# A change to a kernel

A Trainium2 kernel in raw Bass. Each change is traced through the code before it is run; then its result is given, and at the end why.

## The inputs

From the reference program:

~~~python
kernel_name = 'mk_decoder_postln_d1_seqx_r4_98a34b'
~~~

The reference program's inputs, by name, type and shape:

~~~text
x: float32 [4, 512, 256]
ctx_1024: float32 [4, 512, 256]
L0_attn_w_in: float32 [128, 256]
L0_attn_w_out: float32 [256, 128]
L0_attn_w_gate: float32 [256, 256]
L0_attn_b_gate: float32 [256]
L0_attn_log_decay: float32 [64]
L0_attn_frequency: float32 [64]
L0_attn_coupling: float32 [4, 16, 16]
L0_attn_w_mlp1: float32 [1024, 256]
L0_attn_b_mlp1: float32 [1024]
L0_attn_w_mlp2: float32 [256, 1024]
L0_attn_b_mlp2: float32 [256]
L0_attn_ln1_g: float32 [256]
L0_attn_ln1_b: float32 [256]
L0_attn_ln2_g: float32 [256]
L0_attn_ln2_b: float32 [256]
L0_xattn_wq_w: float32 [256, 256]
L0_xattn_wq_b: float32 [256]
L0_xattn_wk_w: float32 [256, 256]
L0_xattn_wk_b: float32 [256]
L0_xattn_wv_w: float32 [256, 256]
L0_xattn_wv_b: float32 [256]
L0_xattn_wo_w: float32 [256, 256]
L0_xattn_wo_b: float32 [256]
L0_ffn_Wr: float32 [48, 256]
L0_ffn_W1: float32 [48, 4, 256, 256]
L0_ffn_b1: float32 [48, 4, 256]
L0_ffn_W2: float32 [48, 4, 256, 64]
L0_ffn_b2: float32 [48, 4, 64]
~~~

## The kernel

This version passes the check below. Parts that the changes do not touch are left out, as marked.

~~~python
from contextlib import ExitStack
import numpy as np
import concourse.bass as bass
from concourse import mybir
F32 = mybir.dt.float32
BF16 = mybir.dt.bfloat16
U32 = mybir.dt.uint32
I32 = mybir.dt.int32
ALU = mybir.AluOpType
ACT = mybir.ActivationFunctionType
AX = mybir.AxisListType
P = 128
B, T, D = 4, 512, 256
TT = T // P
KT = D // P
NK = 64
C = 64
NCH = T // C
CH, CK = 4, 16
MLP = 1024
MT = MLP // P
NH, HD = 16, 16
GH = 4
NG = NH // GH
NPC = 3
NPR = 6
SK = NPR * HD
SX = SK + NPC
K_RUNS = ((0, 1, 3), (0, 1, 2), (0, 1, 1))
Q_RUNS = ((0, 0, 3), (1, 0, 2), (2, 0, 1))
NRD = len(K_RUNS) + len(Q_RUNS)
VW = 32
E, S = 48, 4
M2 = 256
KO = D // S
CAP = int(1.5 * B * T / E)
NP = E // 2
RING = 6
W1C = 2 * KT * S * M2
W2C = 2 * S * (M2 // P) * KO
ARENA = 21120
EPS = 1e-5
NEG = -3.0e38
SHARED = [[(0,), (1,), (2,), (3,)], [(0,), (1,), (2,), (3,)], [(0, 1), (2, 3)], [(0, 1, 2, 3)]]
FIRST = [0, 4, 8, 10]
NSH = 11
SHARED_Q = SHARED[::-1]
TILES_OF = [(0, 1), (2,), (3,), ()]
CUTS = [(2, 3), (2, 3), (0, 4), (0, 0)]
def _cut(tiles, cuts):
    banks = [(i, n, heads) for i in tiles
             for n, heads in enumerate(SHARED_Q[i], sum(len(q) for q in SHARED_Q[:i]))]
    return banks[:cuts[0]], banks[cuts[0]:cuts[1]], banks[cuts[1]:]
SCORED = [_cut(tiles, cuts) for tiles, cuts in zip(TILES_OF, CUTS)]
PREPARE = {
# ... lines 56 to 61 left out
ENTER = {
    (0, 0): ([], [], [("value", 1)]),
}
FINISH = {
    (0, 0): ([], [("heads", 0)], []),
    (0, 1): ([("heads", 1)], [("output", 0)], [("output", 1), ("stats", 0)]),
    (0, 2): ([], [], [("norm", 0)]),
    (0, 3): ([], [], [("turn", 0), ("turn", 1), ("logits", 0)]),
}
HIDDEN = (4, 5, 0, 1)
TWO_PI_HI = 6.28125
TWO_PI_LO = 2 * np.pi - 6.28125
ROUND = 12582912.0
V_G1, V_B1, V_G2, V_B2, V_BM, V_DEC, V_FRQ, V_K, V_Q = 0, 2, 4, 6, 8, 16, 17, 18, 20
VCOLS = 22
R_GATE, R_M2, R_V, R_O = (256 * n for n in range(4))
RCOLS = 4 * 256
class Signal:
    def __init__(self, sem, per, unit=1):
        self.s, self.per, self.unit = sem, per, unit
    def now(self, b, k):
        return (b * self.per + (self.per + k)) * self.unit
    def before(self, b, k):
        return (b * self.per + k) * self.unit
def build(nc, x, ctx_in, w_in, w_gate, w_out, coupling, w_mlp1, w_mlp2, w_q, w_kv, w_o, w_r,
          vecs, rows, b1, b2, experts, out):
    x2_rows = nc.dram_tensor("x2_rows", (B * T, D), F32, kind="Internal").ap()
    sums = nc.dram_tensor("sums", (2 * B * T, D), F32, kind="Internal").ap()
    pieces = nc.dram_tensor("pieces", (2, NPC, KT, P, T), BF16, kind="Internal").ap()
    stack = ExitStack()
    with stack:
        def sb(name, shape, dt=F32):
            return stack.enter_context(nc.sbuf_tensor(name, shape, dt))
        def sem(name):
            return stack.enter_context(nc.semaphore(name))
        def signal(name, per, unit=1):
            return Signal(sem(name), per, unit)
        PS = stack.enter_context(nc.psum_tensor("PS", [P, 8 * 512], F32))
        def bank(n, k=1):
            return PS[:, n * 512:(n + k) * 512]
        X = sb("X", [P, B * TT, D])
        Y = sb("Y", [P, B * TT, D])
        A = sb("arena", [P, ARENA])
# ... lines 105 to 120 left out
        causal = sb("causal", [P, P], BF16)
        Mx = sb("Mx", [P, 2, TT, GH])
        Mr = sb("Mr", [P, TT, GH])
        nst = sb("nst", [P, 2, TT, GH, NPC], BF16)
        zrow = sb("zrow", [P, D])
        rden = sb("rden", [P, TT, GH])
        used = [0]
        def carve(n):
            a = used[0]
            used[0] += n
            assert used[0] <= ARENA, used
            return A[:, a:a + n]
# ... lines 133 to 143 left out
        decay = carve(T)
        rot = carve(T)
        rot2 = carve(T)
        ysc = carve(T)
# ... lines 148 to 156 left out
        mag = carve(1)
        xn1 = carve(TT * D).rearrange("p (t n) -> p t n", t=TT)
        used[0] = 0
        KTs = carve(NH * T // 2).bitcast(BF16).rearrange("p (h n) -> p h n", h=NH)
        QTs = carve(NH * T // 2).bitcast(BF16).rearrange("p (h n) -> p h n", h=NH)
        pbs = carve(2 * GH * T)
        pb = [pbs[:, n * GH * T:(n + 1) * GH * T].rearrange("p (h n) -> p h n", h=GH)
              for n in range(2)]
        oTs = carve(T)
# ... lines 166 to 213 left out
        HB = x_flat[:, 0:1024]
# ... lines 215 to 219 left out
        def reuse():
            m, a = free.pop(0)
            return m[:, a:a + D]
# ... lines 223 to 243 left out
        wc_mm = sem("wc_mm")
        x_in = signal("x_in", 1, 16)
        ln1 = signal("ln1", 2 * TT + TT)
        rs1 = signal("rs1", 2)
        xt1 = signal("xt1", 1)
        xe1 = signal("xe1", 2)
        beta = signal("beta", 2)
# ... lines 251 to 262 left out
        silu = signal("silu", MT)
        m2 = signal("m2", 1)
        ln3 = signal("ln3", 1 + 3 * TT)
        rs3 = signal("rs3", 2)
# ... lines 267 to 279 left out
        kq_in = [signal(f"kq_in{g}", NRD, 16) for g in range(NG)]
        ones = sem("ones")
        vpr = signal("vpr", 2)
        vev = signal("vev", 2)
# ... lines 284 to 334 left out
        stored = sem("stored")
        vset = sem("vset")
        pool_held = sem("pool_held")
        dve_held = sem("dve_held")
        offs = sem("offs")
        SHIFTED, CHOSEN, TOPK = 36, 42, 47
        CONSTS, SETUP = 11, 19
# ... lines 342 to 347 left out
        def wide(ap, n):
            return ap.unsqueeze(1).to_broadcast([ap.shape[0], n, ap.shape[1]])
        spare_banks = [5, 7]
        def spare(k):
            return bank(spare_banks[k % 2])
        def slots(b, do, first=False, last=False):
            for g in ([0] if first else range(1, NG) if last else [1, 2, 3, 0]):
                c = b + 1 if g == 0 and not first else b
                prev = None if first else (c, g - 1) if g > 0 else (b, NG - 1)
                then = None if last and g == NG - 1 else (c, g + 1) if g + 1 < NG else (c + 1, 0)
                for j in range(TT):
                    tables = []
                    if not first and not last:
                        tables.append((PREPARE, b + 1))
                        tables.append((FINISH, b))
                    if g == 0:
                        tables.append((ENTER, c))
                    steps = [], [], []
                    for table, batch in tables:
                        for n, names in enumerate(table.get((g, j), steps[:0])):
                            steps[n].extend((name, batch, k) for name, k in names)
                    do(c, g, j, prev, then, *steps)
        def all_steps(table):
            return [step for lists in table.values() for names in lists for step in names]
# ... lines 372 to 376 left out
        def _(sp):
            sp.sem_inc(x_in.s, 16)
            sp.dma_start(X[:, 0:TT, :], x_v[0]).then_inc(x_in.s, 16)
            sp.dma_start(wi_s, w_in.rearrange("(k p) n -> p k n", p=P)).then_inc(w_in_s, 16)
            sp.dma_start(wg_s, w_gate.rearrange("(k p) n -> p k n", p=P)).then_inc(w_gate_s, 16)
            sp.dma_start(wm1_s, w_mlp1.rearrange("(k p) n -> p k n", p=P)).then_inc(w_mlp, 16)
            sp.dma_start(wm2_s, w_mlp2.rearrange("(k p) n -> p k n", p=P)).then_inc(w_mlp, 16)
            with sp.Fori(1, B) as b:
                sp.wait_ge(x_in.s, x_in.before(b, 1))
                sp.dma_start(X[:, bass.ts(b, TT), :], x_v[b]).then_inc(x_in.s, 16)
            sp.dma_start(row[:, R_M2:RCOLS], rows[:, R_M2:].to_broadcast([P, RCOLS - R_M2]))\
                .then_inc(rows_in, 16)
# ... lines 389 to 391 left out
            sp.dma_start(wr_s[:], w_r.rearrange("(k p) n -> p k n", p=P)).then_inc(w_att, 16)
            sp.wait_ge(x_in.s, x_in.now(B - 1, 1))
            sp.wait_ge(rows_in, 16)
            sp.wait_ge(w_mlp, 32)
            sp.wait_ge(w_att, 64)
            def weights(u, p, first=True, second=True):
                if first:
                    sp.dma_start(slot[u][:, 0:W1C], experts[p][:, 0:W1C])\
                        .then_inc(w1_ring[u].s, 16)
                if second:
                    sp.dma_start(slot[u][:, W1C:], experts[p][:, W1C:])\
                        .then_inc(w2_ring[u].s, 16)
# ... lines 404 to 415 left out
            def context_in(b):
                sp.wait_ge(vpr.s, vpr.before(b, 2))
                sp.dma_start(cT, ctx_v[b]).then_inc(c_in.s, 16)
            def tokens_in(b):
                sp.wait_ge(xtp.s, xtp.before(b, KT))
                sp.dma_start(xs, X[:, bass.ts(b, TT), :]).then_inc(xs_in.s, 16)
            def split_out(b):
                for g in kq_in:
                    sp.wait_ge(g.s, g.before(b, NRD))
                sp.wait_ge(ksd.s, ksd.now(b, KT + 1))
                sp.dma_start(pieces_v[0], kp).then_inc(k_out.s, 16)
                sp.wait_ge(qsd.s, qsd.now(b, KT + 1))
                sp.dma_start(pieces_v[1], qp).then_inc(q_out.s, 16)
            def group_in(b, g):
# ... lines 430 to 432 left out
                sp.wait_ge(stm.s, stm.before(b, (g + 1) * NSH))
                heads = slice(GH * g, GH * g + GH)
                at = GH * (g % 2)
                for n, (dst, runs) in enumerate(((KTs, K_RUNS), (QTs, Q_RUNS))):
                    first = 0
                    for c, step, count in runs:
                        part = pieces[n, c:c + (count if step else 1), g // 2]\
                            .rearrange("c (d h) t -> c d h t", d=HD)[:, :, at:at + GH, :]\
                            .rearrange("c d h t -> c d (h t)")
                        if not step:
                            part = part.to_broadcast([count, HD, GH * T])
                        sp.dma_start(dst[first:first + HD * count, heads, :]
                                     .rearrange("p h t -> p (h t)"), part).then_inc(kq_in[g].s, 16)
                        first += HD * count
            def outputs(b):
                sp.wait_ge(ln4.s, ln4.now(b, 2 + 3 * TT))
                sp.dma_start(x2_v[b], x2b).then_inc(x2o.s, 16)
                sp.dma_start(sums_v[0, b], x2b).then_inc(x2o.s, 16)
# ... lines 451 to 455 left out
            tokens_in(1)
            sp.wait_ge(m2.s, m2.now(B - 1, 1))
            for g in range(NG):
                group_in(0, g)
            context_in(1)
            def relay(b, more=True):
                split_out(b + 1)
                group_in(b + 1, 0)
                if more:
                    tokens_in(b + 2)
                for g in range(1, NG):
                    group_in(b + 1, g)
                if more:
                    context_in(b + 2)
                    outputs(b)
# ... lines 471 to 489 left out
            def refill(r, ring):
                for u in ring:
                    sp.wait_ge(h1m.s, h1m.now((r - 1) * RING + u, 2))
                    weights(u, r * RING + u, second=False)
                    sp.wait_ge(y2m.s, y2m.now((r - 1) * RING + u, 1))
                    weights(u, r * RING + u, first=False)
                    sp.dma_start(b2_s[u], b2[r * RING + u]).then_inc(b_ring[u].s, 16)
# ... lines 497 to 511 left out
        def _(pool):
            for g in (rs1, yrot, res, rs2, rs3):
                pool.sem_inc(g.s, g.per)
            step = [0]
            def const(ins):
                step[0] += 1
                ins.then_inc(consts, 1)
            def settle():
                pool.wait_ge(consts, step[0])
# ... lines 521 to 535 left out
            const(pool.memset(decay.rearrange("p (n c) -> p n c", c=C)[:, :, C - 1:C], 0.0))
            def root(norm, rs, b, k):
                pool.wait_ge(norm.s, norm.now(b, k))
                pool.sem_inc(pool_held, 1)
                pool.tensor_scalar(ve[:], mv[:, :, 1], EPS, None, ALU.add).then_inc(rs.s, 1)
                pool.wait_ge(rs.s, rs.now(b, 1))
                pool.tensor_tensor(rstd[:], ve[:], mhalf[:], ALU.pow).then_inc(rs.s, 1)
            def rotated(b):
                pool.wait_ge(rots.s, rots.now(b, 5))
                pool.wait_ge(hmm.s, hmm.before(b, 1))
                y3 = ysc.rearrange("p (n c) -> p n c", c=C)
                pool.tensor_tensor(yc.rearrange("p (n c) -> p n c", c=C), y3,
                                   wide(cos_t[:], NCH), ALU.mult).then_inc(yrot.s, 1)
                pool.tensor_tensor(ys.rearrange("p (n c) -> p n c", c=C), y3,
                                   wide(sin_t[:], NCH), ALU.mult).then_inc(yrot.s, 1)
            def ahead(b):
                xb, yb = X[:, bass.ts(b, TT), :], Y[:, bass.ts(b, TT), :]
                pool.wait_ge(ln2.s, ln2.now(b, 3 * TT))
                pool.sem_inc(pool_held, 1)
                pool.tensor_tensor(xb, xb, yb, ALU.add).then_inc(res.s, 1)
                pool.wait_ge(res.s, res.now(b, 2))
                pool.wait_ge(rows_in, 16)
                pool.sem_inc(pool_held, 1)
                pool.tensor_tensor(xb, xb, wide(row[:, R_M2:R_M2 + D], TT), ALU.add)\
                    .then_inc(res.s, 1)
            def recurrence(b, then=True):
                rotated(b)
                if then:
                    root(ln1, rs1, b + 1, 2 * TT)
                root(ln2, rs2, b, 2 * TT)
                ahead(b)
            root(ln1, rs1, 0, 2 * TT)
            recurrence(0)
            with pool.Fori(0, B - 2) as b:
                recurrence(b + 1)
                root(ln3, rs3, b, 1 + 2 * TT)
            recurrence(B - 1, then=False)
            root(ln3, rs3, B - 2, 1 + 2 * TT)
            pool.wait_ge(hmm.s, hmm.now(B - 1, 1))
            pool.memset(Vb, 0.0).then_inc(vset, 1)
            pool.wait_ge(vset, 1)
            pool.memset(Vb[:, :, :, HD:HD + 1], 1.0).then_inc(vset, 1)
            root(ln3, rs3, B - 1, 1 + 2 * TT)
            pool.wait_ge(rs3.s, rs3.now(B - 1, 2))
            for g in (xob, msk, rs4):
                pool.sem_inc(g.s, g.per)
            def with_bias(b):
                xb = X[:, bass.ts(b, TT), :]
                pool.wait_ge(xs_in.s, xs_in.now(b, 1))
                pool.sem_inc(pool_held, 1)
                pool.tensor_tensor(xb, xb, wide(row[:, R_O:R_O + D], TT), ALU.add)\
                    .then_inc(xob.s, 1)
            def pool_slot(b, g, j, prev, then, *steps):
                pool.wait_ge(exq.s, exq.now(b, g * NSH + FIRST[j] + len(SHARED[j])))
                pool.sem_inc(pool_held, 1)
                pool.affine_select(out=pb[j % 2][:, :, 0:P], in_=pb[j % 2][:, :, 0:P],
                                   compare_op=ALU.is_ge, fill=0.0, base=0,
                                   pattern=[[0, GH], [1, P]], channel_multiplier=-1)\
                    .then_inc(msk.s, 1)
                for name, c, k in steps[0] + steps[1] + steps[2]:
                    if name == "value" and k == 0:
                        with_bias(c)
                    elif name == "stats":
                        root(ln4, rs4, c, 2 + 2 * TT)
            pool.wait_ge(m2.s, m2.now(B - 1, 1))
            for g in range(NG):
                pool.memset(KTs[SK:SX, GH * g:GH * g + GH, :], 1.0).then_inc(ones, 1)
            pool.wait_ge(ones, NG)
            with_bias(0)
            slots(0, pool_slot, first=True)
            with pool.Fori(0, B - 1) as b:
                slots(b, pool_slot)
            slots(B - 1, pool_slot, last=True)
            root(ln4, rs4, B - 1, 2 + 2 * TT)
            for g in (gix, six, added):
                pool.sem_inc(g.s, g.per * g.unit)
            pool.wait_ge(lge.s, lge.now(B - 1, 1))
            pool.wait_ge(xtp.s, xtp.now(B - 1, KT))
            pool.memset(off[0:64, :], 0.0).then_inc(offs, 1)
            pool.memset(off[64:P, :], float(B * T)).then_inc(offs, 1)
            pool.memset(pair_of, 0.0).then_inc(offs, 1)
            pool.wait_ge(offs, 3)
            pool.affine_select(out=pair_of, in_=pair_of, compare_op=ALU.not_equal, fill=1.0, base=0,
                               pattern=[[-1, 2], [0, CAP]], channel_multiplier=1).then_inc(offs, 1)
            pool.wait_ge(topk, TOPK)
            pool.wait_ge(zsum, 16)
            pool.wait_ge(x2o.s, x2o.now(B - 1, 2))
            def gather(p, u, again=False):
                if again:
                    pool.wait_ge(xgt.s, xgt.now(p - RING, 1))
                    pool.sem_inc(pool_held, 1)
                pool.tensor_copy(gidx[u], icol[:, bass.ds(p, 1)]).then_inc(gix.s, 1)
                pool.wait_ge(gix.s, gix.now(p, 1))
                pool.sem_inc(pool_held, 1)
                pool.indirect_dma_start(
                    xg[u], None, x2_rows,
                    bass.IndirectOffsetOnAxis(ap=gidx[u], axis=0)).then_inc(gathered[u], 16)
            def rows_of(p, u):
                pool.tensor_copy(sidx[u % RING], jcol[:, bass.ds(p, 1)]).then_inc(six.s, 1)
            def scatter(p, u):
                pool.wait_ge(six.s, six.now(p, 1))
                pool.sem_inc(pool_held, 1)
                pool.wait_ge(yws.s, p + 3)
                pool.sem_inc(pool_held, 1)
                pool.indirect_dma_start(
                    sums, bass.IndirectOffsetOnAxis(ap=sidx[u % RING], axis=0), ye[u % RING], None,
                    compute_op=ALU.add).then_inc(scattered, 16)
            def after_addition(p):
                pool.wait_ge(scattered, (p + 1) * 16)
                pool.sem_inc(added.s, 1)
# ... lines 646 to 667 left out
                    .then_inc(froot, 1)
                pool.wait_ge(froot, 4 * b + 2)
                pool.tensor_tensor(fshift[:, tiles], fmv[:, tiles, 0], frstd[:, tiles], ALU.mult)\
                    .then_inc(froot, 1)
                pool.wait_ge(froot, 4 * b + 3)
                pool.tensor_scalar(fshift[:, tiles], fshift[:, tiles], -1.0, None, ALU.mult)\
                    .then_inc(froot, 1)
        @block.vector
        def _(dve):
            for g in (ln1, rots, gpre, hgs, ln2, ln3):
                dve.sem_inc(g.s, g.per)
            step = [0]
            def link(ins):
                step[0] += 1
                ins.then_inc(setup, 1)
                dve.wait_ge(setup, step[0])
            def statistics(sig, src, first, b, k):
                tile = lambda t: src[:, first + t, :]
                dve.sem_inc(dve_held, 1)
                for t in range(TT):
                    dve.bn_stats(stats[:, t, :], tile(t)).then_inc(sig.s, 1)
                dve.wait_ge(sig.s, sig.now(b, k + TT))
                dve.sem_inc(dve_held, 1)
                for t in range(TT):
                    dve.bn_aggr(mv[:, t, :], stats[:, t, :]).then_inc(sig.s, 1)
            def norm(sig, rs, src, dst, first, b, before=None):
                tile = lambda t: src[:, first + t, :]
                dve.wait_ge(rs.s, rs.now(b, 2))
                if before is not None:
                    dve.wait_ge(*before)
                for t in range(TT):
                    dve.tensor_scalar(dst(t), tile(t),
                                      mv[:, t, 0:1], rstd[:, t:t + 1],
                                      ALU.subtract, ALU.mult).then_inc(sig.s, 1)
            def ln_in(b):
                dve.wait_ge(x_in.s, x_in.now(b, 1))
                statistics(ln1, X, b * TT, b, 0)
                norm(ln1, rs1, X, lambda t: xn1[:, t, :], b * TT, b, (xt1.s, xt1.before(b, 1)))
            dve.wait_ge(consts, CONSTS)
            dve.wait_ge(w_vec, 16)
            link(dve.tensor_copy(ph, ph_i))
            link(dve.tensor_scalar(ph, ph, vec[:, V_FRQ:V_FRQ + 1], None, ALU.mult))
            for turn, dst in ((0.0, rot[:, 0:C]), (0.25, rot[:, C:2 * C])):
                link(dve.tensor_scalar(ph_n, ph, float(1 / (2 * np.pi)), turn, ALU.mult, ALU.add))
                link(dve.tensor_scalar(ph_n, ph_n, ROUND, None, ALU.add))
                link(dve.tensor_scalar(ph_n, ph_n, ROUND, None, ALU.subtract))
                link(dve.scalar_tensor_tensor(ph_m, ph_n, -TWO_PI_HI, ph, ALU.mult, ALU.add))
                link(dve.scalar_tensor_tensor(ph_m, ph_n, -TWO_PI_LO, ph_m, ALU.mult, ALU.add))
                link(dve.tensor_scalar(ph_m, ph_m, 2 * np.pi * turn, 3.1415925, ALU.add, ALU.min))
                link(dve.tensor_scalar(dst, ph_m, -3.1415925, None, ALU.max))
            ln_in(0)
            dve.wait_ge(trig, 3)
            link(dve.tensor_scalar(decay, decay, mag, None, ALU.mult))
            link(dve.tensor_scalar(sin_t[0:NK, :], sin_t[0:NK, :], -1.0, None, ALU.mult))
            dve.wait_ge(wc_mm, 1)
            link(dve.tensor_copy(wc_s, bank(0).rearrange("p (k n) -> p k n", k=2)))
            assert step[0] == SETUP, step
            def rotate(b):
                ps0 = bank(2).rearrange("p (n c) -> p n c", c=C)
                ps1 = bank(3).rearrange("p (n c) -> p n c", c=C)
                dve.wait_ge(beta.s, beta.now(b, 1))
                dve.tensor_tensor(rot.rearrange("p (n c) -> p n c", c=C), ps0,
                                  wide(cos_t[:], NCH), ALU.mult).then_inc(rots.s, 1)
                dve.tensor_tensor(rot2.rearrange("p (n c) -> p n c", c=C), ps1,
                                  wide(sin_t[:], NCH), ALU.mult).then_inc(rots.s, 1)
                dve.wait_ge(rots.s, rots.now(b, 2))
                dve.tensor_tensor(rot, rot, rot2, ALU.add).then_inc(rots.s, 1)
                dve.wait_ge(rots.s, rots.now(b, 3))
                dve.wait_ge(yrot.s, yrot.before(b, 2))
                dve.tensor_tensor_scan(ysc[:, ::-1], decay[:, ::-1], rot[:, ::-1], 0.0,
                                       ALU.mult, ALU.add).then_inc(rots.s, 1)
                dve.wait_ge(rots.s, rots.now(b, 4))
                first = ysc.rearrange("p (n c) -> p n c", c=C)[:, 1:, 0]
                dve.tensor_tensor(first, first, ps0[:, :NCH - 1, C - 1], ALU.add)\
                    .then_inc(rots.s, 1)
            def gate_in(b):
                dve.wait_ge(beta.s, beta.now(b, 2))
                dve.wait_ge(w_gate_s, 32)
                dve.wait_ge(hgs.s, hgs.before(b, 1))
                dve.tensor_tensor(gz, bank(6, 2).rearrange("p (t n) -> p t n", t=TT),
                                  wide(row[:, R_GATE:R_GATE + D], TT), ALU.add)\
                    .then_inc(gpre.s, 1)
            def gate_out(b):
                dve.wait_ge(gact.s, gact.now(b, 1))
                dve.wait_ge(hmm.s, hmm.now(b, 1))
                dve.tensor_tensor(hg, bank(2, 2).rearrange("p (t n) -> p t n", t=TT), gz,
                                  ALU.mult).then_inc(hgs.s, 1)
            def residual(b):
                dve.wait_ge(hgs.s, hgs.now(b, 1))
                dve.tensor_tensor(Y[:, bass.ts(b, TT), :], X[:, bass.ts(b, TT), :], hg,
                                  ALU.add).then_inc(res.s, 1)
            def ln_mid(b):
                dve.wait_ge(res.s, res.now(b, 1))
                statistics(ln2, Y, b * TT, b, 0)
                norm(ln2, rs2, Y, lambda t: xn[:, t, :], b * TT, b, (xt2.s, xt2.before(b, 1)))
            def ln_out(b):
                dve.wait_ge(res.s, res.now(b, 3))
                dve.wait_ge(m2.s, m2.now(b, 1))
                xb = X[:, bass.ts(b, TT), :]
                dve.tensor_tensor(xb, bank(6, 2).rearrange("p (t n) -> p t n", t=TT), xb,
                                  ALU.add).then_inc(ln3.s, 1)
            def ln_out_norm(b):
                dve.wait_ge(ln3.s, ln3.now(b, 1))
                statistics(ln3, X, b * TT, b, 1)
                norm(ln3, rs3, X, lambda t: X[:, b * TT + t, :], b * TT, b)
            def recurrence(b, then=True):
                rotate(b)
                gate_in(b)
                if then:
                    ln_in(b + 1)
                gate_out(b)
                residual(b)
                ln_mid(b)
# ... lines 781 to 792 left out
            def rest(read, done, parts, left, bias):
                def step(b, m):
                    dve.wait_ge(read.s, read.now(b, m + 1))
                    dve.wait_ge(done.s, done.before(b, KT + 1))
                    dve.scalar_tensor_tensor(left[:, m, :], spare(m), vec[:, bias + m:bias + m + 1],
                                             parts[:, 0, m, :], ALU.add, ALU.subtract)\
                        .then_inc(done.s, 1)
                return step
            def last_piece(read, done, parts, left):
                def step(b, k):
                    dve.wait_ge(read.s, read.now(b, KT + 1))
                    dve.wait_ge(done.s, done.now(b, KT))
                    dve.tensor_tensor(parts[:, 2], left, parts[:, 1], ALU.subtract)\
                        .then_inc(done.s, 1)
                return step
            def dve_value(b, m):
                dve.wait_ge(vpr.s, vpr.now(b, m + 1))
                dve.wait_ge(vset, 2)
                dve.wait_ge(pvs.s, pvs.before(b, 2 * TT * (m + 1)))
                bias = row[:, R_V + P * m:R_V + P * m + P].rearrange("p (h d) -> p h d", d=HD)
                for t in range(TT):
                    ins = dve.tensor_tensor(Vb[:, t, 8 * m:8 * m + 8, 0:HD],
                                            spare(m)[:, t * P:(t + 1) * P]
                                            .rearrange("p (h d) -> p h d", d=HD), bias, ALU.add)
                ins.then_inc(vev.s, 1)
            def maxima(group, banks):
                for i, u, heads in banks:
                    b, g = group
                    w = (i + 1) * P
                    if u == 0:
                        dve.wait_ge(mneg.s, mneg.now(b, 4 * (g - 1)) if g >= 2
                                    else mneg.before(b, 4 * (NG + g - 1)))
                    dve.wait_ge(smm.s, smm.now(b, g * NSH + u + 1))
                    dve.tensor_reduce(Mx[:, g % 2, i, heads[0]:heads[-1] + 1],
                                      bank((g * NSH + u) % 2)[:, 0:len(heads) * w]
                                      .rearrange("p (h n) -> p h n", h=len(heads)),
                                      AX.X, ALU.max).then_inc(mxs.s, 1)
# ... lines 830 to 843 left out
            def divide(b, g):
                o = spare(1).rearrange("p (t h v) -> p t h v", t=TT, h=GH)
                dve.wait_ge(otp.s, otp.now(b, g + 1))
                if g == 0:
                    dve.wait_ge(o2t.s, o2t.before(b, KT))
                dve.reciprocal(rden[:], o[:, :, :, HD]).then_inc(odv.s, 1)
                dve.wait_ge(odv.s, odv.now(b, 2 * g + 1))
                dve.tensor_tensor(
                    otok[:, :, g * GH * HD:(g + 1) * GH * HD]
                    .rearrange("p t (h v) -> p t h v", h=GH), o[:, :, :, 0:HD],
                    rden[:].unsqueeze(3).to_broadcast([P, TT, GH, HD]), ALU.mult)\
                    .then_inc(odv.s, 1)
            def dve_output(b, m):
                dve.wait_ge(omm.s, omm.now(b, m + 1))
                dve.wait_ge(xob.s, xob.now(b, 1))
                dve.wait_ge(x2o.s, x2o.before(b, 2))
                dve.wait_ge(x2t.s, x2t.before(b, KT))
                dve.tensor_tensor(x2b[:, 2 * m:2 * m + 2, :],
                                  spare(m).rearrange("p (t n) -> p t n", t=2),
                                  X[:, bass.ds(b * TT + 2 * m, 2), :], ALU.add).then_inc(ln4.s, 1)
            def dve_stats(b, k):
                dve.wait_ge(ln4.s, ln4.now(b, 2))
                statistics(ln4, x2b, 0, b, 2)
            def dve_norm(b, k):
                norm(ln4, rs4, x2b, lambda t: x2b[:, t, :], 0, b)
            dve_steps = {"key": rest(ksa, ksd, kp, kr, V_K), "query": rest(qsa, qsd, qp, qr, V_Q),
                         "value": dve_value, "split_k": last_piece(ksa, ksd, kp, kr),
                         "split_q": last_piece(qsa, qsd, qp, qr), "output": dve_output,
                         "stats": dve_stats, "norm": dve_norm}
            def dve_do(steps):
                for name, c, k in steps:
                    if name in dve_steps:
                        dve_steps[name](c, k)
            def dve_slot(b, g, j, prev, then, *steps):
                shares = SCORED[j] if then is not None else ([], [], [])
                maxima(then, shares[0])
                if j == 0 and prev is not None:
                    divide(*prev)
                dve_do(steps[0])
                maxima(then, shares[1])
                dve_do(steps[1])
                maxima(then, shares[2])
                if j == 2 and then is not None:
                    negate(*then)
                dve_do(steps[2])
# ... lines 889 to 906 left out
            def then(ins):
                steps[0] += 1
                ins.then_inc(topk, 1)
                dve.wait_ge(topk, steps[0])
# ... lines 911 to 952 left out
            def second_half(p):
                dve.wait_ge(h1m.s, h1m.now(p, 2))
                dve.wait_ge(htm.s, htm.before(p, 2))
                dve.tensor_copy(HB[:, 512:1024], bank(2)).then_inc(hed.s, 1)
            def hidden_bias(p):
                for a in range(2):
                    dve.wait_ge(htm.s, htm.now(p, a + 1))
                    if a == 0:
                        dve.wait_ge(y2m.s, y2m.before(p, 1))
                    dve.tensor_tensor(
                        hb[:, a * 512:(a + 1) * 512].rearrange("p (c n) -> p c n", c=8),
                        bank(3 + a).rearrange("p (c n) -> p c n", c=8),
                        b1_s[:, bass.ds(p, 1), 4 * a:4 * a + 4, :]
                        .rearrange("p e c a -> p (e c a)").unsqueeze(2).to_broadcast([P, 8, CAP]),
                        ALU.add).then_inc(hbs.s, 1)
            def weigh(p, u):
                dve.wait_ge(y2m.s, y2m.now(p, 1))
                dve.wait_ge(added.s, p + 1)
                dve.tensor_scalar(ye[u % RING], bank(5 + u % 2)[:, 0:D], wcol[:, bass.ds(p, 1)],
                                  None, ALU.mult).then_inc(yws.s, 1)
# ... lines 973 to 997 left out
        def _(act):
# ... lines 999 to 1007 left out
            act.wait_ge(setup, 9)
            act.activation(sin_t[:], rot[:, 0:C], ACT.Sin).then_inc(trig, 1)
            act.wait_ge(setup, 16)
            act.activation(cos_t[:], rot[:, C:2 * C], ACT.Sin).then_inc(trig, 1)
            def turned(xT, xt, xe, used, g, be, b, at):
                act.wait_ge(xt.s, xt.now(b, 1))
                act.wait_ge(*used)
                for k in range(KT):
                    act.activation(xT[:, k, :], bank(at + k), ACT.Identity,
                                   bias=vec[:, be + k:be + k + 1],
                                   scale=vec[:, g + k:g + k + 1]).then_inc(xe.s, 1)
            def turned_1(b):
                turned(xT1, xt1, xe1, (beta.s, beta.before(b, 2)), V_G1, V_B1, b, 4)
            def turned_2(b):
                turned(xT2, xt2, xe2, (m1.s, m1.before(b, MT)), V_G2, V_B2, b, 0)
            def sigmoid(b):
                act.wait_ge(gpre.s, gpre.now(b, 1))
                act.activation(gz, gz, ACT.Sigmoid).then_inc(gact.s, 1)
            def hidden(b, tiles):
                for m in tiles:
                    act.wait_ge(m1.s, m1.now(b, m + 1))
                    act.wait_ge(m2.s, m2.before(b, 1))
                    act.activation(hid[:, m, :], bank(HIDDEN[m % 4]), ACT.Silu,
                                   bias=vec[:, V_BM + m:V_BM + m + 1]).then_inc(silu.s, 1)
# ... lines 1032 to 1047 left out
            act.wait_ge(res.s, res.now(B - 1, 1))
            def plain(written, read, dst):
                def step(b, k):
                    act.wait_ge(written.s, written.now(b, k + 1))
                    act.activation(dst[:, k, :], spare(k), ACT.Copy).then_inc(read.s, 1)
                return step
            def first_piece(made, read, sent, parts, bias):
                def step(b, m):
                    act.wait_ge(made.s, made.now(b, m + 1))
                    act.wait_ge(sent.s, sent.before(b, 1))
                    act.activation(parts[:, 0, m, :], spare(m), ACT.Identity,
                                   bias=vec[:, bias + m:bias + m + 1]).then_inc(read.s, 1)
                return step
            def middle_piece(done, read, parts, left):
                def step(b, k):
                    act.wait_ge(done.s, done.now(b, KT))
                    act.activation(parts[:, 1], left, ACT.Copy).then_inc(read.s, 1)
                return step
            def act_logits(b, k):
                act.wait_ge(lgm.s, lgm.now(b, 1))
                act.activation(LGs[:, b, :], spare(0)[0:64, :], ACT.Copy).then_inc(lge.s, 1)
            def minus_max(b, g):
                for m in range(2):
                    act.wait_ge(ntp.s, ntp.now(b, 2 * g + m + 1))
                    act.activation(QTs[SK:SX, GH * g + 2 * m:GH * g + 2 * m + 2, :],
                                   spare(m).bitcast(BF16)[SK:SX, :]
                                   .rearrange("p (h n) -> p h n", h=2), ACT.Copy)\
                        .then_inc(nte.s, 1)
# ... lines 1076 to 1088 left out
            def group_out(b, g):
                act.wait_ge(otp.s, otp.now(b, g) if g > 0 else otp.before(b, NG))
                act.wait_ge(pvs.s, pvs.now(b, TT * (g + 1)))
                act.activation(oTs, bank(6), ACT.Copy).then_inc(oev.s, 1)
            act_steps = {"query_in": plain(xtp, xte, aT),
# ... lines 1094 to 1096 left out
                         "split_q": middle_piece(qsd, qsa, qp, qr),
                         "heads": plain(o2t, o2e, oT2), "turn": plain(x2t, x2e, x2T),
                         "logits": act_logits}
            def act_do(steps):
                for name, c, k in steps:
                    if name in act_steps:
                        act_steps[name](c, k)
            def act_slot(b, g, j, prev, then, *steps):
                if j == 0 and prev is not None:
                    group_out(*prev)
                exponentials(b, g, j)
                act_do(steps[0] + steps[1])
                if j == TT - 1 and then is not None:
                    minus_max(*then)
                act_do(steps[2])
# ... lines 1112 to 1129 left out
            def tokens(p):
                act.wait_ge(xgt.s, xgt.now(p, 1))
                act.wait_ge(h1m.s, h1m.before(p, 2))
                act.activation(xgT.rearrange("p k n -> p (k n)"), bank(0)[:, 0:KT * P], ACT.Copy)\
                    .then_inc(xge.s, 1)
            def first_half(p):
                act.wait_ge(h1m.s, h1m.now(p, 1))
                act.wait_ge(htm.s, htm.before(p, 1))
                act.activation(HB[:, 0:512], bank(1), ACT.Copy).then_inc(hea.s, 1)
            def gelu(p):
                for a in range(2):
                    act.wait_ge(hbs.s, hbs.now(p, a + 1))
                    act.activation(hb[:, a * 512:(a + 1) * 512], hb[:, a * 512:(a + 1) * 512],
                                   ACT.Gelu).then_inc(gel.s, 1)
# ... lines 1144 to 1167 left out
        def _(pe):
            for g in (xt1, beta, hmm, xt2, m1, m2):
                pe.sem_inc(g.s, g.per)
            def turn(ln, xt, src, b, at, read):
                pe.wait_ge(*read)
                for t in range(TT):
                    pe.wait_ge(ln.s, ln.now(b, 2 * TT + t + 1))
                    for j in range(KT):
                        mm = pe.transpose(bank(at + j)[:, t * P:(t + 1) * P],
                                          src[:, t, j * P:(j + 1) * P], ident[:])
                mm.then_inc(xt.s, 1)
            def turn_1(b):
                turn(ln1, xt1, xn1, b, 4, (silu.s, silu.before(b - 1, MT)))
            def turn_2(b):
                turn(ln2, xt2, xn, b, 0, (xe2.s, xe2.before(b, KT)))
            def project(b, free=None):
                pe.wait_ge(xe1.s, xe1.now(b, KT))
                pe.wait_ge(hgs.s, hgs.before(b, 1))
                for v in range(2):
                    for k in range(KT):
                        mm = pe.matmul(bank(2 + v), wi_s[:, k, v * P:(v + 1) * P], xT1[:, k, :],
                                       start=(k == 0), stop=(k == KT - 1))
                mm.then_inc(beta.s, 1)
                if free is not None:
                    pe.wait_ge(ln3.s, free)
                for t in range(TT):
                    for k in range(KT):
                        mm = pe.matmul(PS[:, 6 * 512 + t * D:6 * 512 + (t + 1) * D],
                                       xT1[:, k, t * P:(t + 1) * P], wg_s[:, k, :],
                                       start=(k == 0), stop=(k == KT - 1))
                mm.then_inc(beta.s, 1)
            def mix(b):
                pe.wait_ge(yrot.s, yrot.now(b, 2))
                for t in range(TT):
                    for k, y in enumerate((yc, ys)):
                        mm = pe.matmul(PS[:, 2 * 512 + t * D:2 * 512 + (t + 1) * D],
                                       y[:, t * P:(t + 1) * P], wc_s[:, k, :],
                                       start=(k == 0), stop=(k == 1))
                mm.then_inc(hmm.s, 1)
            def expand(b, tiles):
                pe.wait_ge(xe2.s, xe2.now(b, KT))
                for m in tiles:
                    pe.wait_ge(silu.s, silu.before(b, MT + m - 3) if m < 4 else silu.now(b, m - 3))
                    for k in range(KT):
                        mm = pe.matmul(bank(HIDDEN[m % 4]), wm1_s[:, k, m * P:(m + 1) * P],
                                       xT2[:, k, :], start=(k == 0), stop=(k == KT - 1))
                    mm.then_inc(m1.s, 1)
            def shrink(b, tiles):
                pe.wait_ge(silu.s, silu.now(b, MT))
                for t in tiles:
                    for m in range(MT):
                        mm = pe.matmul(PS[:, 6 * 512 + t * D:6 * 512 + (t + 1) * D],
                                       hid[:, m, t * P:(t + 1) * P], wm2_s[:, m, :],
                                       start=(m == 0), stop=(m == MT - 1))
                if t == TT - 1:
                    mm.then_inc(m2.s, 1)
            pe.wait_ge(consts, CONSTS)
            turn(ln1, xt1, xn1, 0, 4, (silu.s, MT))
            pe.wait_ge(w_mix, 32)
            for v in range(2):
                mm = pe.matmul(PS[:, v * D:(v + 1) * D], cb_s, wout_s[:, v, :],
                               start=True, stop=True)
            mm.then_inc(wc_mm, 1)
            pe.wait_ge(w_in_s, 16)
            pe.wait_ge(w_gate_s, 32)
            project(0)
            pe.wait_ge(setup, SETUP)
            mix(0)
            turn(ln1, xt1, xn1, 1, 4, (xe1.s, xe1.now(0, KT)))
            turn_2(0)
            project(1)
            pe.wait_ge(w_mlp, 32)
            with pe.Fori(0, B - 2) as b:
                expand(b, range(MT))
                mix(b + 1)
                pe.wait_ge(gpre.s, gpre.now(b + 1, 1))
                shrink(b, range(TT))
                turn_1(b + 2)
                turn_2(b + 1)
                project(b + 2, ln3.now(b, 1))
            expand(B - 2, range(MT))
            mix(B - 1)
            pe.wait_ge(gpre.s, gpre.now(B - 1, 1))
            shrink(B - 2, range(TT))
            turn_2(B - 1)
            for g in (xtp, kpr, qpr, vpr, smm, ntp, stm, pvs, otp, o2t, omm, x2t, lgm):
                pe.sem_inc(g.s, g.per)
            pe.wait_ge(w_att, 16 * 4)
            read_by = {0: None, 1: None}
            def take(k, sig, value):
                if read_by[k % 2] is not None:
                    pe.wait_ge(*read_by[k % 2])
                read_by[k % 2] = (sig.s, value)
                return spare(k)
            def turned(o, src, k):
                for t in range(TT):
                    mm = pe.transpose(o[:, t * P:(t + 1) * P], src[:, t, k * P:(k + 1) * P],
                                      ident[:])
                return mm
            def pe_query_in(b, k):
                if k == 0:
                    pe.wait_ge(xs_in.s, xs_in.now(b, 1))
                turned(take(k, xte, xte.now(b, k + 1)), xs, k).then_inc(xtp.s, 1)
            def projected(o, xt, w, m):
                for t in range(2):
                    for k in range(KT):
                        mm = pe.matmul(o[:, t * D:(t + 1) * D],
                                       xt[:, k, (2 * m + t) * P:(2 * m + t + 1) * P], w[:, k, :],
                                       start=(k == 0), stop=(k == KT - 1))
                return mm
            def pe_features(o, w, xt):
                for k in range(KT):
                    mm = pe.matmul(o, w[:, k, :], xt[:, k, :], start=(k == 0), stop=(k == KT - 1))
                return mm
            def pe_key(b, m):
                pe.wait_ge(c_in.s, c_in.now(b, 1))
                pe_features(take(m, ksd, ksd.now(b, m + 1)), wkv_s[:, :, m * P:(m + 1) * P], cT)\
                    .then_inc(kpr.s, 1)
            def pe_query(b, m):
                pe.wait_ge(xte.s, xte.now(b, KT))
                pe_features(take(m, qsd, qsd.now(b, m + 1)), wq_s[:, :, m * P:(m + 1) * P], aT)\
                    .then_inc(qpr.s, 1)
            def pe_value(b, m):
                pe.wait_ge(c_in.s, c_in.now(b, 1))
                o = take(m, vev, vev.now(b, m + 1))
                for t in range(TT):
                    for k in range(KT):
                        mm = pe.matmul(o[:, t * P:(t + 1) * P], cT[:, k, t * P:(t + 1) * P],
                                       wkv_s[:, k, D + m * P:D + (m + 1) * P],
                                       start=(k == 0), stop=(k == KT - 1))
                mm.then_inc(vpr.s, 1)
            def scores(group, banks):
                for i, u, heads in banks:
# ... lines 1301 to 1312 left out
                    for a, h in enumerate(heads):
                        mm = pe.matmul(o[:, a * w:(a + 1) * w],
                                       QTs[0:SK, g * GH + h, i * P:(i + 1) * P],
                                       KTs[0:SK, g * GH + h, 0:w], start=False, stop=True,
                                       skip_group_check=True)
                    mm.then_inc(smm.s, 1)
            def minus_max(b, g):
                pe.wait_ge(mneg.s, mneg.now(b, 4 * (g + 1)))
                for m in range(2):
                    o = take(m, nte, nte.now(b, 2 * g + m + 1)).bitcast(BF16)
                    for h in range(2):
                        for i in range(TT):
                            mm = pe.transpose(o[SK:SX, (TT * h + i) * P:(TT * h + i + 1) * P],
                                              nst[:, g % 2, i, 2 * m + h, :], identb[:])
                    mm.then_inc(ntp.s, 1)
            def shifted(b, g, j):
# ... lines 1329 to 1331 left out
                for n, heads in enumerate(SHARED[j], FIRST[j]):
# ... lines 1333 to 1338 left out
                    for a, h in enumerate(heads):
                        mm = pe.matmul(bank(2 + n % 3)[:, a * w:(a + 1) * w],
                                       KTs[0:SX, g * GH + h, j * P:(j + 1) * P],
                                       QTs[0:SX, g * GH + h, j * P:T], start=True, stop=True)
                    mm.then_inc(stm.s, 1)
                    yield
            def values(b, g, j):
                pe.wait_ge(msk.s, msk.now(b, g * TT + j + 1))
                if j == 0:
                    pe.wait_ge(oev.s, oev.now(b, g) if g > 0 else oev.before(b, NG))
                    if g % 2 == 0:
                        pe.wait_ge(vev.s, vev.now(b, g // 2 + 1))
                for h in range(GH):
                    mm = pe.matmul(bank(6)[VW * h:VW * (h + 1), j * P:T], Vb[:, j, g * GH + h, :],
                                   pb[j % 2][:, h, 0:T - j * P], start=(j == 0),
                                   stop=(j == TT - 1))
                mm.then_inc(pvs.s, 1)
            def heads_out(b, g):
                pe.wait_ge(oev.s, oev.now(b, g + 1))
                o = take(1, odv, odv.now(b, 2 * g + 2))
                for t in range(TT):
                    mm = pe.transpose(o[:, t * P:(t + 1) * P], oTs[:, t * P:(t + 1) * P], ident[:])
                mm.then_inc(otp.s, 1)
            def pe_heads(b, k):
                pe.wait_ge(odv.s, odv.now(b, 2 * NG))
                turned(take(k, o2e, o2e.now(b, k + 1)), otok, k).then_inc(o2t.s, 1)
            def pe_output(b, m):
                pe.wait_ge(o2e.s, o2e.now(b, KT))
                projected(take(m, ln4, ln4.now(b, m + 1)), oT2, wo_s, m).then_inc(omm.s, 1)
            def pe_turn(b, k):
                pe.wait_ge(ln4.s, ln4.now(b, 2 + 3 * TT))
                turned(take(k, x2e, x2e.now(b, k + 1)), x2b, k).then_inc(x2t.s, 1)
            def pe_logits(b, k):
                pe.wait_ge(x2e.s, x2e.now(b, KT))
                o = take(0, lge, lge.now(b, 1))
                for k in range(KT):
                    mm = pe.matmul(o[0:64, :], wr_s[:, k, :], x2T[:, k, :],
                                   start=(k == 0), stop=(k == KT - 1))
                mm.then_inc(lgm.s, 1)
            pe_steps = {"query_in": pe_query_in, "key": pe_key,
                        "query": pe_query, "value": pe_value, "heads": pe_heads,
                        "output": pe_output, "turn": pe_turn, "logits": pe_logits}
            def pe_do(steps):
                for name, c, k in steps:
                    if name in pe_steps:
                        pe_steps[name](c, k)
# ... lines 1385 to 1420 left out
            minus_max(0, 0)
            pe.wait_ge(ones, NG)
            slots(0, pe_slot, first=True)
            for k in range(2):
# ... lines 1425 to 1439 left out
            def tokens(p, u, r):
                pe.wait_ge(gathered[u], 16 * (r + 1))
                pe.wait_ge(xge.s, xge.before(p, 1))
                for k in range(KT):
                    mm = pe.transpose(bank(0)[:, k * P:(k + 1) * P],
                                      xg[u][:, k * P:(k + 1) * P], ident[:])
                mm.then_inc(xgt.s, 1)
            def first(p, u, r):
                pe.wait_ge(xge.s, xge.now(p, 1))
                pe.wait_ge(w1_ring[u].s, w1_ring[u].now(r, 1))
                for n in range(2):
                    pe.wait_ge((hea, hed)[n].s, (hea, hed)[n].before(p, 1))
                    for k in range(KT):
                        for e in range(2):
                            mm = pe.matmul(bank(1 + n)[CAP * e:CAP * (e + 1), :],
                                           xgT[:, k, CAP * e:CAP * (e + 1)],
                                           w1_of[u][:, e, k, n * 512:(n + 1) * 512],
                                           start=(k == 0), stop=(k == KT - 1))
                    mm.then_inc(h1m.s, 1)
            def across(p):
                for a in range(2):
                    pe.wait_ge((hea, hed)[a].s, (hea, hed)[a].now(p, 1))
                    pe.wait_ge(hbs.s, hbs.before(p, a + 1))
                    for c in range(4):
                        n = 4 * a + c
                        mm = pe.transpose(bank(3 + a)[:, c * P:(c + 1) * P],
                                          HB[:, n * P:(n + 1) * P], ident[:])
                    mm.then_inc(htm.s, 1)
# ... lines 1468 to 1508 left out
def kernel(**inputs):
    from concourse import bacc as _bacc
    from concourse.bass_utils import run_bass_kernel_spmd as _run
    i = {k: np.asarray(v) for k, v in inputs.items()}
    w = lambda n: i["L0_" + n]
    col = lambda v: v.reshape(-1, P).T
    twice = lambda v: np.concatenate([v, v])[:, None]
    swap = lambda m: np.concatenate([m[NK:], m[:NK]])
    none = np.zeros((D, 32 - NP), np.float32)
    by_part = lambda m: m.reshape(KT, 2 * GH, HD, -1).swapaxes(1, 2).reshape(m.shape)
    def blocks(m):
        out = np.zeros((P, P), m.dtype)
        for g in range(2 * CH):
            out[CK * g:CK * g + CK, CK * g:CK * g + CK] = m[g % CH]
        return out
# ... lines 1524 to 1550 left out
    args = [nc.dram_tensor(n, a.shape, mybir.dt.from_np(a.dtype), kind="ExternalInput").ap()
            for n, a in arrays.items()]
    out = nc.dram_tensor("out", (B, T, D), F32, kind="ExternalOutput").ap()
# ... lines 1554 to 1556 left out
~~~

## The check

Each version is built for the chip and then run in the instruction-level simulator with its race detector on. The run must end, and the outputs must be finite and agree with the reference within bounds. A version can fail by a data race, a semaphore race, a deadlock, NaN or inf, wrong values, a read of memory that it has not written, or a refusal by the build. The simulator fills memory that was never written with NaN and refuses most reads of bytes that still belong to an earlier tile.

## Change 1, to the kernel above

~~~diff
--- before.py
+++ after.py
@@ -575,6 +575,10 @@
             pool.memset(Vb, 0.0).then_inc(vset, 1)
             pool.wait_ge(vset, 1)
             pool.memset(Vb[:, :, :, HD:HD + 1], 1.0).then_inc(vset, 1)
+            pool.wait_ge(m2.s, m2.now(B - 1, 1))
+            for g in range(NG):
+                pool.memset(KTs[SK:SX, GH * g:GH * g + GH, :], 1.0).then_inc(ones, 1)
+            pool.wait_ge(ones, NG)
             root(ln3, rs3, B - 1, 1 + 2 * TT)
             pool.wait_ge(rs3.s, rs3.now(B - 1, 2))
             for g in (xob, msk, rs4):
@@ -597,10 +601,6 @@
                         with_bias(c)
                     elif name == "stats":
                         root(ln4, rs4, c, 2 + 2 * TT)
-            pool.wait_ge(m2.s, m2.now(B - 1, 1))
-            for g in range(NG):
-                pool.memset(KTs[SK:SX, GH * g:GH * g + GH, :], 1.0).then_inc(ones, 1)
-            pool.wait_ge(ones, NG)
             with_bias(0)
             slots(0, pool_slot, first=True)
             with pool.Fori(0, B - 1) as b:
@@ -703,11 +703,13 @@
                 dve.wait_ge(x_in.s, x_in.now(b, 1))
                 statistics(ln1, X, b * TT, b, 0)
                 norm(ln1, rs1, X, lambda t: xn1[:, t, :], b * TT, b, (xt1.s, xt1.before(b, 1)))
+            dve.wait_ge(x_in.s, x_in.now(0, 1))
+            statistics(ln1, X, 0, 0, 0)
             dve.wait_ge(consts, CONSTS)
             dve.wait_ge(w_vec, 16)
             link(dve.tensor_copy(ph, ph_i))
             link(dve.tensor_scalar(ph, ph, vec[:, V_FRQ:V_FRQ + 1], None, ALU.mult))
-            for turn, dst in ((0.0, rot[:, 0:C]), (0.25, rot[:, C:2 * C])):
+            def phase(turn, dst):
                 link(dve.tensor_scalar(ph_n, ph, float(1 / (2 * np.pi)), turn, ALU.mult, ALU.add))
                 link(dve.tensor_scalar(ph_n, ph_n, ROUND, None, ALU.add))
                 link(dve.tensor_scalar(ph_n, ph_n, ROUND, None, ALU.subtract))
@@ -715,7 +717,9 @@
                 link(dve.scalar_tensor_tensor(ph_m, ph_n, -TWO_PI_LO, ph_m, ALU.mult, ALU.add))
                 link(dve.tensor_scalar(ph_m, ph_m, 2 * np.pi * turn, 3.1415925, ALU.add, ALU.min))
                 link(dve.tensor_scalar(dst, ph_m, -3.1415925, None, ALU.max))
-            ln_in(0)
+            norm(ln1, rs1, X, lambda t: xn1[:, t, :], 0, 0, (xt1.s, xt1.before(0, 1)))
+            phase(0.0, rot[:, 0:C])
+            phase(0.25, rot[:, C:2 * C])
             dve.wait_ge(trig, 3)
             link(dve.tensor_scalar(decay, decay, mag, None, ALU.mult))
             link(dve.tensor_scalar(sin_t[0:NK, :], sin_t[0:NK, :], -1.0, None, ALU.mult))
@@ -1234,8 +1238,8 @@
             pe.wait_ge(setup, SETUP)
             mix(0)
             turn(ln1, xt1, xn1, 1, 4, (xe1.s, xe1.now(0, KT)))
+            project(1)
             turn_2(0)
-            project(1)
             pe.wait_ge(w_mlp, 32)
             with pe.Fori(0, B - 2) as b:
                 expand(b, range(MT))
~~~

### Trace

1. Hunks.
- Hunks 1 and 2 (pool): the block `wait_ge(m2.s, m2.now(B - 1, 1))`, four `KTs[SK:SX]` memsets on `ones` and `wait_ge(ones, NG)` moves from before `with_bias(0)` to before `root(ln3, rs3, B - 1, ...)`. It touches the arena, `m2`, `ones`, `rs3`.
- Hunk 3 (DVE): the `x_in` wait and `statistics(ln1, X, 0, 0, 0)` run before the `consts` wait; the loop becomes `phase`. It touches `stats`, `mv`, `ln1`.
- Hunk 4 (DVE): `norm(ln1, ...)` for batch 0 precedes both `phase` calls. It touches `xn1`, `rstd`, `rot`, `setup`.
- Hunk 5 (PE): `project(1)` precedes `turn_2(0)`. It touches banks 2, 3, 6, 7 and 0, 1, with `beta`, `xe1`, `hgs`, `xt2`.

2. Can the earlier `m2` wait block pool forever? `m2.now(3, 1)` = 5 needs `shrink(3)`, which needs `turn_2(3)`, hence ln2 normalisation and `root(ln2, rs2, 3)`. That root sits in `recurrence(B - 1, then=False)`, before the block. `root(ln3, rs3, 3)` itself awaits `ln3.now(3, 9)`, and `ln_out` already holds `dve.wait_ge(m2.s, m2.now(b, 1))`, so the new wait adds nothing that the next root did not need. The position of `shrink(3)` on PE is in left-out lines.

3. Do the earlier memsets overwrite live first-phase data? `KTs` is arena columns 0 to 4095 (16·512/2), partitions 96 to 98. The first-phase occupants of those columns are in lines 133 to 143, left out. At `m2` = 5, `shrink(3)` has completed, following `silu.now(3, 8)`, `xe2`, and `hmm`, `hgs` of batch 3, so weights, `hid`, `xT`, `xn` and `hg` have had their last readers. What remains touches `X`, `stats`, `mv`, `ve`, `rstd` and PSUM. SP's unchanged `group_in(0, g)` fills the same columns after the same `m2.now(B - 1, 1)`, on partitions 0 to 95, disjoint from the memsets. The only ordering lost is against ln3 of batch 3, whose `ve[:]`, `rstd[:]`, `mv[:, ...]` are indexed as tensors; their declarations are left out. `pool.wait_ge(ones, NG)` still follows, and PE keeps `pe.wait_ge(ones, NG)`.

4. Do statistics need anything from the skipped waits? `bn_stats` reads `X[:, 0:4]` after `x_in.now(0, 1)` = 32 (16 preload plus 16 DMA); SP issues the batch 1 load only after `x_in.before(1, 1)` = 32. `stats` and `mv` are written by DVE, with `wait_ge(ln1, 12 + 4)` between. No constant is read. `ln1` goes 12 → 20, and the counts match the old `ln_in(0)`.

5. Does `norm` before `phase` deadlock? It awaits `rs1.now(0, 2)` = 4 from pool's `root(ln1, rs1, 0, 8)`, which awaits `ln1` = 20, already given. Pool's earlier constants in lines 521 to 535 are left out. The printed `decay` memset is counted by `const`; DVE passes `consts` ≥ 11 before its first link in the passing code, so those 11 need no `setup`. An uncounted pool wait on `setup` 9 or 16 there cannot be seen. `xt1.before(0, 1)` = 1 is PE's preload, met at once.

6. Link counts: 2 + 7 = 9, + 7 = 16, + 3 = 19 = `SETUP`. ACT's waits on `setup` 9 and 16 still mark the ends of the two phases. `norm` writes `xn1`, carved apart from `rot`, and its neighbouring links use `ph`. Later `ln_in(1)` rewrites `stats`/`mv` after many blocking links and `beta.now(0, 1)`, which descends from `norm(0)` through `turn` and `xe1`.

7. Is `project(1)` safe without `turn_2(0)` ahead of it? It awaits `xe1.now(1, 2)` = 6 and `hgs.before(1, 1)` = 2, the increment of `gate_out(0)`.
- Banks 2, 3: `gate_out(0)` is the last reader of `mix(0)` output, and `hgs` = 2 is its completion. `rotate(0)` read them before `yrot`, before `mix(0)`.
- Banks 6, 7: the reader is `gate_in(0)` (`gpre`). `gate_out(0)` awaits `gact.now(0, 1)`, and `sigmoid` awaits `gpre.now(0, 1)`, so `hgs` = 2 covers it.
- `xT1` reads are covered by `xe1`.

8. Cycle through ACT? `turned_1(1)` needs `xt1.now(1, 1)`, issued just before, and `beta.before(1, 2)` = 4, from `project(0)`. A hang needs ACT to run `turned_2(0)` before `turned_1(1)`. That order is in lines 1032 to 1047, left out; PE produces `xt1`(1) before `xt2`(0) in both versions. `gate_out(0)` needs `hmm`(0) and `sigmoid(0)`, neither dependent on `turn_2(0)`.

9. `turn_2(0)` after `project(1)`: it writes banks 0, 1 after `ln2.now(0, 8 + t + 1)`. Bank 0's earlier reader, the `wc_s` copy, is covered by `pe.wait_ge(setup, SETUP)`. DVE reaches `ln_mid(0)` without needing `beta`(1). `rotate(1)` follows `ln_mid(0)` on DVE and rewrites `rot` as before. `expand(0)` still awaits `xe2.now(0, KT)`. Each `beta` increment is separated by consumer waits exactly as before.

10. No printed line yields a fault. The riskiest access is `project(1)` writing banks 2, 3, 6, 7, closed by `pe.wait_ge(hgs.s, hgs.before(b, 1))`. The residual risks are the left-out ACT order (a hang) and the left-out arena occupants under the memsets. The forecast is a pass.

Verdict before the run: it passes the check (chance of passing: 80 in 100).

### Result

The version failed with a data race.

~~~text
RaceCondition: Serialization hazard (Pool instruction with Q7 core 6 writing SBUF partitions 96-111 then Pool instruction with Q7 core 0 writing SBUF partitions 96-111): the earlier instruction is Pool instruction #56 and engine Pool is only synchronized with Pool instructions through #55 when the current instruction issues; two Q7 cores both reading, or both writing, the same 16 SBUF partitions at the same time can corrupt data and hang the Pool engine (seen on trn2 hardware). Make the Pool engine wait for the earlier instruction's completion before it issues the current one.
Earlier instruction:
I-710 :  PL Memset wait:S[vset]>=1 out=[dt.float32@arena_set+13840:[[21120, 128], [32, 64]]] mode=Const constant=1065353216  update:S[vset]++1
Current instruction:
I-712 :  PL Memset wait:S[m2]>=5 out=[dt.bfloat16@arena_set+4055040:[[42240, 3], [1, 2048]]] mode=Const constant=16256  update:S[ones]++1
~~~

## Trying a fix

The message says that Pool instruction #56, the memset of 1.0 into `Vb[:, :, :, HD:HD + 1]` (wait `vset` >= 1), was not known complete when the first `KTs[SK:SX]` memset issued (wait `m2` >= 5). The first starts at partition 0, so core 6 writes partitions 96-111. The second starts at SK = 96, and cores are counted from there, so core 0 writes the same 16 partitions. Its `m2` wait orders it after PE, not after #56. Before the change, `root(ln3, rs3, B - 1, ...)` and `rs3.now(B - 1, 2)` stood between them; the moved block of the first hunk lost that. A repair can make Pool await the second `vset` increment. Placing it directly after #56 keeps the early block. The four `KTs` memsets share one start partition, and the `ones` wait closes them.

~~~diff
--- before.py
+++ after.py
@@ -576,4 +576,5 @@
             pool.wait_ge(vset, 1)
             pool.memset(Vb[:, :, :, HD:HD + 1], 1.0).then_inc(vset, 1)
+            pool.wait_ge(vset, 2)
             pool.wait_ge(m2.s, m2.now(B - 1, 1))
             for g in range(NG):
~~~

The two `Vb` memsets raise `vset` to exactly 2, so the new wait is always met and brings Pool's knowledge through #56 before any `KTs` memset. No count changes, and DVE's own wait on `vset` 2 stands. What the printed lines leave open is `norm` writing `xn1` before the phases, whose `ph` buffers are declared in left-out lines, and the left-out ACT order beside `project(1)`. A pass is likely. Chance of passing: 84 in 100.

The patched version passed the check.

The run confirms the cause and the forecast; the `xn1` and ACT-order worries, which rested on left-out lines, brought no fault. The patched version was not run on a chip. `pool.wait_ge(vset, 2)` cures the fault: Pool now waits for the conflicting instruction itself. It gives up only the overlap of the two memsets that the rule forbids, and every part of the change stays. Hunks 3 to 5 were not tested alone.

## Why change 1 failed

The deciding rule comes from the message: two Q7 cores must not both read, or both write, the same 16 partitions at once, even where the bytes differ. The Trainium skill, "GPSIMD Engine Reference", states that consecutive Pool instructions do not order the cores. Pool's own waits on `rs3` protected these lines before the change. Chip harm, corruption or a hang, rests on the message's report from trn2; a chip was not run.

The trace in hindsight. Step 3 went wrong: "The only ordering lost is against ln3 of batch 3". It weighed byte overlap with first-phase data and other engines, and never looked at the Pool instruction now directly ahead. The move also lifts the memsets above `pool.wait_ge(rs3.s, rs3.now(B - 1, 2))`, Pool's own completion wait after the `Vb` memset. In the failing version the printed code shows `vset` = 2 awaited only by DVE in `dve_value`, and a 128-partition memset followed by one on `SK:SX` = 96:99. Pairing these with no Pool wait on the first between them would have raised the question.

Step 10, "No printed line yields a fault", is therefore false, and its list of residual risks leaves out the hazard that the printed memsets show. The semaphore counts of steps 4 to 8 recount correctly; `hgs` = 2 assumes a left-out declaration. The two residual risks, the ACT order and the arena occupants, stand unchanged in the patched version, and the check raised neither.

To carry over. When a Pool instruction or a wait between Pool instructions is moved, find the earlier Pool instructions whose completion Pool has not awaited. Count the cores of each operand from its start partition. If different cores would both read, or both write, the same 16 partitions, even with disjoint bytes, Pool must first wait for the earlier instruction's completion. A wait on a later Pool instruction that completes only after it also serves, as the `rs3` waits did here. List the same-engine waits that the move jumps over, not only the cross-engine ones.
